# A change to a kernel

A Trainium2 kernel in raw Bass. Each change is traced through the code before it is run; then its result is given, and at the end why.

## The kernel

This version passes the check below. Lines that stand in the diff are not repeated here, as marked.

~~~python
import concourse.bass as bass
from concourse import mybir
from contextlib import ExitStack
P = 128
TABLES = 26
# ... lines 6 to 18 stand in the diff
G_EXT = F + HALF
BANK = 512
def pair_index(i, j):
    return i * F - i * (i + 1) // 2 + (j - i - 1)
def feature_order(table_rows):
    by_size = sorted(range(TABLES), key=lambda t: table_rows[t])
    small = by_size[LOOKED_UP - 1::-1]
# ... lines 26 to 32 stand in the diff
    batch, H1, H2 = dense.shape[0], w1.shape[1], w2.shape[1]
    tiles = batch // P
    pairs = tiles // 2
    H1C, H2C = H1 // P, H2 // P
    PAIRS = F * (F - 1) // 2
    order = feature_order([t.shape[0] for t in tables])
    small = [tables[t] for t in order[GATHERED - 1:]]
# ... lines 40 to 48 stand in the diff
            return ctx.enter_context(nc.sbuf_tensor(name, shape, dt))
        def pb(name, shape):
# ... lines 51 to 72 stand in the diff
        b1_sb = sb("b1_sb", [P, H1C])
# ... lines 74 to 109 stand in the diff
        s_xT = sem("tiles_in_xT")
        s_w1d = sem("w1_dense_summed")
        s_mm = sem("mlp_products")
# ... lines 113 to 137 stand in the diff
        def cols(us):
# ... lines 139 to 252 stand in the diff
                                         xT[0:CHUNK, c, us[0]:us[-1] + 1, :], start=(c == 0), stop=False)
                    last = nc.tensor.matmul(bank, w1d_sb[:, q * P:(q + 1) * P],
                                            xT[:, CHUNKS, us[0]:us[-1] + 1, :], start=False, stop=True)
# ... lines 256 to 262 stand in the diff
            def first_layer(i, us, tiles_before, chunks=range(H1C)):
                for q in chunks:
                    if q == 0:
                        pe.wait_ge(s_xT, 2 * (tiles_before + len(us)))
                    layer(i, us, q)
            def second_layer(i, us):
                for q in range(H1C, H1C + H2C):
# ... lines 270 to 411 stand in the diff
                    act.wait_ge(s_mm, STEPS * i + q + 1)
# ... lines 413 to 473 stand in the diff
    from concourse.bass_utils import run_bass_kernel_spmd
    nc = bacc.Bacc("TRN2", target_bir_lowering=False, num_devices=1)
    arrays = {}
    def dram(name, a):
# ... lines 478 to 492 stand in the diff
    w1 = np.asarray(inputs["W_top1"])
    place = [0] + [t + 1 for t in order]
    rows = np.empty((F_PER_CHUNK, HALF, CHUNKS), np.int64)
    for f in range(F):
        for k in range(1, HALF + 1):
            i, j = sorted((place[f], place[(f + k) % F]))
            rows[f % F_PER_CHUNK, k - 1, f // F_PER_CHUNK] = P + pair_index(i, j)
    w1_pairs = w1[rows.reshape(CHUNK, CHUNKS)]
# ... lines 501 to 507 stand in the diff
    r = run_bass_kernel_spmd(nc, [arrays], core_ids=[0])
    return r.results[0]["out_y"]
~~~

## The check

Each version is built for the chip and then run in the instruction-level simulator with its race detector on. The run must end, and the outputs must be finite and agree with the reference within bounds. A version can fail by a data race, a semaphore race, a deadlock, NaN or inf, wrong values, a read of memory that it has not written, or a refusal by the build. The simulator fills memory that was never written with NaN and refuses most reads of bytes that still belong to an earlier tile.

## Change 1, to the kernel above

~~~diff
--- before.py
+++ after.py
@@ -6,13 +6,17 @@
 F = TABLES + 1
 HALF = F // 2
 QUAD = 32
-FEAT_PITCH = 28
+QUADS = P // QUAD
 GROUP = 4
-LOOKED_UP = 7
+LOOKED_UP = 8
 GATHERED = F - LOOKED_UP
 GROUPS = -(-GATHERED // GROUP)
-LOOK_GROUPS = -(-LOOKED_UP // 2)
+LOOK_GROUPS = LOOKED_UP // 2
+SLOTS = 3
 MARK_SLOTS = 4
+UNIT = 4
+UNITS = QUAD // UNIT
+GRAM_BANKS = 3
 F_PER_CHUNK = 9
 CHUNKS = F // F_PER_CHUNK
 CHUNK = F_PER_CHUNK * HALF
@@ -26,7 +30,7 @@
     return [t for t in range(TABLES) if t not in small] + small
 def row_chunk(rows):
     return max(r for r in range(1, P + 1) if rows % r == 0)
-def tower(nc, dense, ids, ids_in_pairs, row_numbers, tables, eye, w1_pairs, w1, b1, w2, b2, w3, out):
+def tower(nc, dense, ids_by_sample, ids_in_pairs, row_numbers, tables, eye, w1_pairs, w1, b1, w2, b2, w3, out):
     fp32, fp32r, i32 = mybir.dt.float32, mybir.dt.float32r, mybir.dt.int32
     ALU = mybir.AluOpType
     ACT = mybir.ActivationFunctionType
@@ -40,9 +44,8 @@
     R = [row_chunk(t.shape[0]) for t in small]
     N_CHUNKS = [t.shape[0] // r for t, r in zip(small, R)]
     MAX_CHUNKS = max(N_CHUNKS)
-    dense_v = dense.rearrange("(p t) d -> p t d", t=tiles)
-    ids_v = ids.rearrange("(p t) f -> p t f", t=tiles)
-    out_v = out.rearrange("(p t) o -> o p t", t=tiles)
+    HALF_CHUNKS = -(-MAX_CHUNKS // 2)
+    assert LOOKED_UP % 2 == 0 and H1C == 4 and H2C == 2 and GROUPS == 5
     ctx = ExitStack()
     with ctx:
         def sb(name, shape, dt=fp32):
@@ -51,22 +54,20 @@
             return ctx.enter_context(nc.psum_tensor(name, shape, fp32))
         def sem(name):
             return ctx.enter_context(nc.semaphore(name))
-        idx = sb("idx", [P, 2, TABLES], i32)
-        emb = sb("emb", [P, 2, GATHERED, P])
-        raw_then_y = sb("raw_then_y", [P, max(MAX_CHUNKS, tiles) * P])
+        idx = sb("idx", [P, tiles, TABLES], i32)
+        emb = sb("emb", [P, SLOTS, GATHERED * P])
         hi = [sb(f"hi_{s}", [P, N_CHUNKS[s], P], fp32r) for s in range(LOOKED_UP)]
         lo = [sb(f"lo_{s}", [P, N_CHUNKS[s], P], fp32r) for s in range(LOOKED_UP)]
         row_no = sb("row_no", [P, LOOKED_UP, MAX_CHUNKS])
-        id_cols = sb("id_cols", [P, LOOKED_UP, 2 * P], i32)
-        marks = sb("marks", [P, MARK_SLOTS, MAX_CHUNKS, 2 * P], fp32r)
+        id_cols = sb("id_cols", [P, 2, LOOKED_UP, 2 * P], i32)
+        marks = sb("marks", [P, MARK_SLOTS, HALF_CHUNKS, 2 * P], fp32r)
         ident = sb("ident", [P, P])
-        feats = sb("feats", [P, 2, P, FEAT_PITCH])
+        feats = sb("feats", [P, 2, P, QUAD])
+        gram_sb = sb("gram_sb", [P, QUAD, F])
         dots = sb("dots", [P, G_EXT * QUAD])
         pair_dots = sb("pair_dots", [P, 2, F, HALF])
         xT = sb("xT", [P, CHUNKS + 1, 2, P])
         w1p_sb = sb("w1p_sb", [CHUNK, CHUNKS, H1])
-        w1a_sb = sb("w1a_sb", [P, H1])
-        w1b_sb = sb("w1b_sb", [P, H1])
         w1d_sb = sb("w1d_sb", [P, H1])
         w2_sb = sb("w2_sb", [P, H1C, H2])
         w3_sb = sb("w3_sb", [P, H2C])
@@ -74,36 +75,39 @@
         b2_sb = sb("b2_sb", [P, H2C])
         h1T = sb("h1T", [P, H1C, 2 * P])
         h2T = sb("h2T", [P, H2C, 2 * P])
-        places = [raw_then_y[:, 0:MAX_CHUNKS * P].rearrange("p (c d) -> p c d", d=P),
+        y_sb = sb("y_sb", [1, 2, 2 * P])
+        last_slot = emb[:, SLOTS - 1, :]
+        places = [last_slot[:, 0:MAX_CHUNKS * P].rearrange("p (c d) -> p c d", d=P),
                   dots[:, :].rearrange("p (c d) -> p c d", d=P),
                   h1T[:, :, :].rearrange("p c (u d) -> p (c u) d", d=P),
-                  xT[:, :, :, :].rearrange("p c u d -> p (c u) d")]
+                  xT[:, :, :, :].rearrange("p c u d -> p (c u) d"),
+                  last_slot[:, MAX_CHUNKS * P:(MAX_CHUNKS + 8) * P].rearrange("p (c d) -> p c d", d=P)]
         PLACES = len(places)
-        y_sb = raw_then_y[0:1, 0:P * tiles].rearrange("o (p t) -> o p t", t=tiles)
+        w1b_sb = h2T[:, :, :].rearrange("p c n -> p (c n)")
         def waiting(s):
             return places[s % PLACES][0:R[s], 0:N_CHUNKS[s], :]
         flip_ps = pb("flip_ps", [P, 2, GROUP, P])
-        gram_ps = pb("gram_ps", [P, QUAD, QUAD])
+        gram_ps = pb("gram_ps", [P, GRAM_BANKS, BANK])
         pairs_ps = pb("pairs_ps", [P, CHUNKS, P])
         mlp_ps = pb("mlp_ps", [P, 2, BANK])
+        s_idx = [sem("first_idx_loaded"), sem("idx_loaded")]
         s_ident = sem("ident_loaded")
         s_weights = sem("weights_loaded")
-        s_raw = [sem(f"raw_table_loaded_{v}") for v in range(4)]
+        s_raw = [sem(f"raw_table_loaded_{v}") for v in range(PLACES)]
         s_rows = sem("row_numbers_loaded")
-        s_cols = sem("id_columns_loaded")
+        s_cols = [sem(f"id_columns_loaded_{b}") for b in range(2)]
+        s_emb = [[sem(f"gathered_{v}_{k}") for k in range(GROUPS)] for v in range(SLOTS)]
+        s_dense = [sem(f"dense_loaded_{v}") for v in range(SLOTS)]
+        s_pads = sem("feature_pads_zeroed")
         s_hi = sem("tables_hi")
         s_lo = sem("tables_lo")
-        s_marked = sem("tables_marked")
-        s_looked = sem("tables_looked_up")
-        s_idx = [sem(f"idx_loaded_{u}") for u in range(2)]
-        s_emb = [[sem(f"emb_{u}_{k}") for k in range(GROUPS)] for u in range(2)]
-        s_dense = [sem(f"dense_loaded_{u}") for u in range(2)]
-        s_free = sem("load_slots_free")
-        s_open = sem("gather_slots_open")
-        s_zeroed = sem("psum_zeroed")
+        s_marked = sem("half_tables_marked")
+        s_looked = sem("half_tables_looked_up")
         s_flip = sem("groups_flipped")
-        s_kept = [sem("even_groups_kept"), sem("odd_groups_kept")]
-        s_gram = sem("tiles_grammed")
+        s_kept = [sem("even_tiles_groups_kept"), sem("odd_tiles_groups_kept")]
+        s_found = sem("looked_up_groups_kept")
+        s_gram = sem("gram_units_done")
+        s_cut = [sem("gram_quads_kept_by_act"), sem("gram_quads_kept_by_dve")]
         s_blocks = sem("dots_transposed")
         s_unroll = sem("tiles_unrolled")
         s_pairs = sem("tiles_paired")
@@ -113,25 +117,20 @@
         s_act = sem("mlp_activations")
         s_out = sem("out_stored")
         block = ctx.enter_context(nc.Block())
-        turns = []
-        for k in range(max(GROUPS, LOOK_GROUPS)):
-            turns += [("tile0", k)] * (k < GROUPS) + [("look", k)] * (k < LOOK_GROUPS)
-        turns += [("tile1", k) for k in range(GROUPS)]
-        FLIP = [[turns.index((f"tile{u}", k)) for k in range(GROUPS)] for u in range(2)]
-        LOOK = [turns.index(("look", k)) for k in range(LOOK_GROUPS)]
-        PER_PAIR = len(turns)
-        assert PER_PAIR % 2 == 0
-        def kept_before(i, m, bank):
-            return PER_PAIR // 2 * i + (m + 1 - bank) // 2
         def features_in(k):
             return range(GROUP * k, min(GROUP * (k + 1), GATHERED))
-        def looked_in(k):
-            return range(2 * k, min(2 * k + 2, LOOKED_UP))
         def tables_in(k):
             return [f for f in features_in(k) if f]
-        FIRST_BEFORE_LOOK = [[], [], [0], [1]]
-        FIRST_LATER = [2, 3]
-        assert GROUPS == 5 and LOOK_GROUPS == 4 and H1C == 4
+        TURNS = [("look", 0), ("tile0", 0), ("look", 1), ("tile0", 1), ("look", 2), ("tile0", 2),
+                 ("tile0", 3), ("look", 3), ("tile0", 4)] + [("tile1", k) for k in range(GROUPS)]
+        PER_PAIR = len(TURNS)
+        def turn(i, what, k):
+            return PER_PAIR * i + TURNS.index((what, k))
+        def emptied_by(m):
+            i, (what, k) = m // PER_PAIR, TURNS[m % PER_PAIR]
+            if what == "look":
+                return s_found, LOOK_GROUPS * i + k + 1
+            return s_kept[what == "tile1"], GROUPS * i + k + 1
         STEPS = H1C + H2C + 1
         BOTH = range(2)
         LAST = [(pairs - 1 + u, range(u, u + 1)) for u in range(2)]
@@ -139,114 +138,137 @@
             return slice(us[0] * P, (us[-1] + 1) * P)
         @block.sync
         def _(sp):
-            def load_idx(i, u):
-                sp.dma_start(idx[:, u:u + 1, :], ids_v[:, bass.ds(2 * i + u, 1), :]).then_inc(s_idx[u], 16)
-            def load_dense(i, u):
-                sp.dma_start(emb[:, u, 0:1, :], dense_v[:, bass.ds(2 * i + u, 1), :]).then_inc(s_dense[u], 16)
             def load_columns(i):
-                sp.dma_start(id_cols[:, :, :], ids_in_pairs[bass.ds(i, 1), :, :].broadcast_to(
-                    [P, LOOKED_UP, 2 * P])).then_inc(s_cols, 16)
-            load_idx(0, 0)
-            load_idx(0, 1)
+                sp.dma_start(id_cols[:, i % 2, :, :], ids_in_pairs[i:i + 1, :, :].broadcast_to(
+                    [P, LOOKED_UP, 2 * P])).then_inc(s_cols[i % 2], 16)
+            def load_dense(t):
+                sp.dma_start(emb[:, t % SLOTS, 0:P], dense[P * t:P * (t + 1), :]).then_inc(s_dense[t % SLOTS], 16)
+            def load_table(s):
+                sp.dma_start(waiting(s), small[s].rearrange("(p c) d -> p c d", c=N_CHUNKS[s])
+                             ).then_inc(s_raw[s % PLACES], 16)
+            def store(t, round_no):
+                sp.wait_ge(s_act, STEPS * (round_no + 1))
+                sp.dma_start(out[P * t:P * (t + 1), :].rearrange("p o -> o p"),
+                             y_sb[:, (t // 2) % 2, (t % 2) * P:(t % 2 + 1) * P]).then_inc(s_out, 16)
+            sp.dma_start(idx[:, 0, :], ids_by_sample[:, 0, :]).then_inc(s_idx[0], 16)
             load_columns(0)
             sp.dma_start(row_no[:, :, :], row_numbers).then_inc(s_rows, 16)
+            load_table(0)
+            sp.dma_start(idx[:, 1:tiles, :], ids_by_sample[:, 1:tiles, :]).then_inc(s_idx[1], 16)
+            load_table(1)
             sp.dma_start(ident[:, :], eye).then_inc(s_ident, 16)
-            load_dense(0, 0)
-            load_dense(0, 1)
-            for s in range(LOOKED_UP):
+            load_dense(0)
+            load_dense(1)
+            for s in range(2, LOOKED_UP):
                 if s >= PLACES:
                     sp.wait_ge(s_lo, s - PLACES + 1)
-                sp.dma_start(waiting(s), small[s].rearrange("(p c) d -> p c d", c=N_CHUNKS[s])
-                             ).then_inc(s_raw[s % PLACES], 16)
+                load_table(s)
+            load_columns(1)
             sp.dma_start(w1p_sb[:, :, :], w1_pairs).then_inc(s_weights, 16)
-            sp.dma_start(w1a_sb[:, :], w1[0:P, :]).then_inc(s_weights, 16)
-            sp.dma_start(w1b_sb[:, :], w1[P + PAIRS:2 * P + PAIRS, :]).then_inc(s_weights, 16)
+            sp.dma_start(w1d_sb[:, :], w1[0:P, :]).then_inc(s_weights, 16)
+            sp.dma_start(w1b_sb, w1[P + PAIRS:2 * P + PAIRS, :]).then_inc(s_weights, 16)
             sp.dma_start(w2_sb[:, :, :], w2.rearrange("(c p) n -> p c n", p=P)).then_inc(s_weights, 16)
             sp.dma_start(w3_sb[:, :], w3).then_inc(s_weights, 16)
             sp.dma_start(b1_sb[:, :], b1).then_inc(s_weights, 16)
             sp.dma_start(b2_sb[:, :], b2).then_inc(s_weights, 16)
-            with sp.Fori(1, pairs) as i:
-                sp.wait_ge(s_marked, LOOKED_UP * i)
-                sp.sem_inc(s_free, 1)
-                load_columns(i)
-                for u in range(2):
-                    sp.wait_ge(s_flip, GROUPS * (2 * (i - 1) + u + 1))
-                    sp.sem_inc(s_free, 1)
-                    load_idx(i, u)
-                    load_dense(i, u)
-            sp.wait_ge(s_act, 1 + STEPS * (pairs + 1))
-            sp.dma_start(out_v, y_sb[:, :, :]).then_inc(s_out, 16)
-            sp.wait_ge(s_out, 16)
+            sp.wait_ge(s_lo, LOOKED_UP)
+            load_dense(2)
+            for t in range(SLOTS, tiles):
+                sp.wait_ge(s_flip, GROUPS * (t - SLOTS + 1))
+                load_dense(t)
+                i = t // 2
+                if t % 2 == 0 and i + 1 < pairs:
+                    sp.wait_ge(s_marked, 2 * LOOKED_UP * i)
+                    load_columns(i + 1)
+                if t % 2 and i >= 2:
+                    store(2 * (i - 2), i - 2)
+                    store(2 * (i - 2) + 1, i - 2)
+            store(tiles - 4, pairs - 2)
+            store(tiles - 3, pairs - 2)
+            store(tiles - 2, pairs - 1)
+            store(tiles - 1, pairs)
+            sp.wait_ge(s_out, 16 * tiles)
         @block.gpsimd
         def _(pool):
-            def body(i, first):
-                for u in range(2):
-                    pool.wait_ge(s_idx[u], 16 * i + 16)
-                    if not first:
-                        pool.wait_ge(s_flip, GROUPS * (2 * (i - 1) + u + 1))
-                    pool.sem_inc(s_open, 1)
-                    for k in range(GROUPS):
-                        for f in tables_in(k):
-                            nc.gpsimd.indirect_dma_start(
-                                emb[:, u, f, :], None, tables[order[f - 1]][:, :],
-                                bass.IndirectOffsetOnAxis(ap=idx[:, u, order[f - 1]:order[f - 1] + 1], axis=0),
-                            ).then_inc(s_emb[u][k], 16)
-            body(0, True)
-            with pool.Fori(1, pairs) as i:
-                body(i, False)
+            for t in range(tiles):
+                v = t % SLOTS
+                if t < 2:
+                    pool.wait_ge(s_idx[t], 16)
+                if t == SLOTS - 1:
+                    pool.wait_ge(s_lo, LOOKED_UP)
+                if t >= SLOTS:
+                    pool.wait_ge(s_flip, GROUPS * (t - SLOTS + 1))
+                for k in range(GROUPS):
+                    for f in tables_in(k):
+                        nc.gpsimd.indirect_dma_start(
+                            emb[:, v, f * P:(f + 1) * P], None, tables[order[f - 1]][:, :],
+                            bass.IndirectOffsetOnAxis(ap=idx[:, t, order[f - 1]:order[f - 1] + 1], axis=0),
+                        ).then_inc(s_emb[v][k], 16)
         @block.tensor
         def _(pe):
-            def flip(i, u, k, first):
-                m = FLIP[u][k]
-                pe.wait_ge(s_emb[u][k], 16 * len(tables_in(k)) * (i + 1))
+            def await_bank(m):
+                if m >= 2:
+                    pe.wait_ge(*emptied_by(m - 2))
+            def flip(t, k):
+                i, u, v = t // 2, t % 2, t % SLOTS
+                m = turn(i, f"tile{u}", k)
+                await_bank(m)
+                pe.wait_ge(s_emb[v][k], 16 * len(tables_in(k)) * (t // SLOTS + 1))
                 if k == 0:
-                    pe.wait_ge(s_dense[u], 16 * (i + 1))
-                if not first or m >= 2:
-                    pe.wait_ge(s_kept[m % 2], kept_before(i, m, m % 2))
+                    pe.wait_ge(s_dense[v], 16 * (t // SLOTS + 1))
                 for f in features_in(k):
-                    last = nc.tensor.transpose(flip_ps[:, m % 2, f % GROUP, :], emb[:, u, f, :], ident[:, :])
+                    last = nc.tensor.transpose(flip_ps[:, m % 2, f % GROUP, :], emb[:, v, f * P:(f + 1) * P],
+                                               ident[:, :])
                 last.then_inc(s_flip, 1)
-            def look_up(i, k, first):
-                m = LOOK[k]
-                if not first or m >= 2:
-                    pe.wait_ge(s_kept[m % 2], kept_before(i, m, m % 2))
-                for s in looked_in(k):
-                    if first:
+            def look_up(i, k):
+                m = turn(i, "look", k)
+                await_bank(m)
+                for s in (2 * k, 2 * k + 1):
+                    half = N_CHUNKS[s] // 2
+                    if i == 0:
                         pe.wait_ge(s_lo, s + 1)
-                    pe.wait_ge(s_marked, LOOKED_UP * i + s + 1)
-                    for c in range(N_CHUNKS[s]):
-                        for part in (hi, lo):
-                            last = nc.tensor.matmul(
-                                flip_ps[:, m % 2, 2 * (s % 2):2 * (s % 2) + 2, :], part[s][0:R[s], c, :],
-                                marks[0:R[s], s % MARK_SLOTS, c, :], start=(c == 0 and part is hi),
-                                stop=(c == N_CHUNKS[s] - 1 and part is lo))
-                    last.then_inc(s_looked, 1)
-            def gram(i, u, rows, first):
-                if rows[0] == 0:
-                    for bank in range(2):
-                        pe.wait_ge(s_kept[bank], kept_before(i, (FLIP[1][0], PER_PAIR)[u], bank))
-                    if not first or u:
-                        pe.wait_ge(s_blocks, 2 * (2 * i + u))
-                for n in rows:
-                    for j in range(P // QUAD):
-                        row = feats[:, u, QUAD * j + n, 0:F]
-                        last = nc.tensor.matmul(gram_ps[QUAD * j:QUAD * j + F, n, 0:F], row, row,
+                    for x in range(2):
+                        h = 2 * s + x
+                        pe.wait_ge(s_marked, 2 * LOOKED_UP * i + h + 1)
+                        for c in range(half):
+                            for part in (hi, lo):
+                                last = nc.tensor.matmul(
+                                    flip_ps[:, m % 2, 2 * (s % 2):2 * (s % 2) + 2, :],
+                                    part[s][0:R[s], half * x + c, :],
+                                    marks[0:R[s], h % MARK_SLOTS, c, :],
+                                    start=(x == 0 and c == 0 and part is hi),
+                                    stop=(x == 1 and c == half - 1 and part is lo))
+                        last.then_inc(s_looked, 1)
+            def gram(t, n0):
+                u = t % 2
+                if n0 == 0:
+                    pe.wait_ge(s_kept[u], GROUPS * (t // 2 + 1))
+                    pe.wait_ge(s_found, LOOK_GROUPS * (t // 2 + 1))
+                for n in (n0, n0 + 1):
+                    unit = UNITS * t + n
+                    b = unit % GRAM_BANKS
+                    if unit >= GRAM_BANKS:
+                        for engine in range(2):
+                            pe.wait_ge(s_cut[engine], unit - GRAM_BANKS + 1)
+                    for a in range(UNIT):
+                        four = feats[:, u, QUADS * (UNIT * n + a):QUADS * (UNIT * n + a + 1), :]
+                        last = nc.tensor.matmul(gram_ps[:, b, a * QUADS * F:(a + 1) * QUADS * F],
+                                                four.rearrange("d j f -> d (j f)"), four[:, :, 0:F],
                                                 start=True, stop=True)
-                if rows[-1] == QUAD - 1:
                     last.then_inc(s_gram, 1)
-            def pair_rows(i, u, first):
-                pe.wait_ge(s_unroll, 2 * i + u + 1)
-                if not first:
-                    pe.wait_ge(s_xT, 2 * (2 * i + u))
-                rows = pair_dots[:, u, :, :].rearrange("p f k -> p (f k)")
+            def pair_rows(t):
+                pe.wait_ge(s_unroll, t + 1)
+                if t:
+                    pe.wait_ge(s_xT, 2 * t)
+                rows = pair_dots[:, t % 2, :, :].rearrange("p f k -> p (f k)")
                 for c in range(CHUNKS):
                     last = nc.tensor.transpose(pairs_ps[0:CHUNK, c, :], rows[:, CHUNK * c:CHUNK * (c + 1)],
                                                ident[:, :])
                 last.then_inc(s_pairs, 1)
             def layer(i, us, q):
                 bank = mlp_ps[:, q % 2, 0:len(us) * P]
-                if q != 1:
-                    pe.wait_ge(s_act, 1 + STEPS * i + max(q - 1, 0))
+                if q != 1 and (i or q):
+                    pe.wait_ge(s_act, STEPS * i + max(q - 1, 0))
                 if q < H1C:
                     for c in range(CHUNKS):
                         nc.tensor.matmul(bank, w1p_sb[:, c, q * P:(q + 1) * P],
@@ -256,7 +278,7 @@
                 else:
                     for c in range(H1C):
                         if q == H1C:
-                            pe.wait_ge(s_act, 1 + STEPS * i + c + 1)
+                            pe.wait_ge(s_act, STEPS * i + c + 1)
                         last = nc.tensor.matmul(bank, w2_sb[:, c, (q - H1C) * P:(q - H1C + 1) * P],
                                                 h1T[:, c, cols(us)], start=(c == 0), stop=(c == H1C - 1))
                 last.then_inc(s_mm, 1)
@@ -270,142 +292,166 @@
                     layer(i, us, q)
             def third_layer(i, us):
                 for c in range(H2C):
-                    pe.wait_ge(s_act, 1 + STEPS * i + H1C + c + 1)
+                    pe.wait_ge(s_act, STEPS * i + H1C + c + 1)
                     last = nc.tensor.matmul(mlp_ps[0:1, 0, 0:len(us) * P], w3_sb[:, c:c + 1], h2T[:, c, cols(us)],
                                             start=(c == 0), stop=(c == H2C - 1))
                 last.then_inc(s_mm, 1)
-            def tile0_and_look_up(i, first):
-                for k in range(GROUPS):
-                    if k == GROUPS - 1 and not first:
-                        first_layer(i - 1, BOTH, 2 * (i - 1), FIRST_LATER[0:1])
-                    flip(i, 0, k, first)
-                    if not first:
-                        first_layer(i - 1, BOTH, 2 * (i - 1),
-                                    FIRST_BEFORE_LOOK[k] if k < GROUPS - 1 else FIRST_LATER[1:])
-                    if k < LOOK_GROUPS:
-                        look_up(i, k, first)
-                    if k == 0 and not first:
-                        pair_rows(i - 1, 1, False)
-            def gram0_and_flips(i, groups, first):
-                for k in range(groups):
-                    gram(i, 0, range(QUAD * k // groups, QUAD * (k + 1) // groups), first)
-                    flip(i, 1, k, first)
-            def body(i, first):
-                tile0_and_look_up(i, first)
-                gram0_and_flips(i, GROUPS - 1, first)
-                if first:
-                    flip(i, 1, GROUPS - 1, True)
-                    gram(i, 1, range(QUAD), True)
-                    pair_rows(i, 0, True)
-                else:
+            def looking_up(i):
+                before = (i - 1, BOTH, 2 * (i - 1))
+                look_up(i, 0)
+                if i:
+                    pair_rows(2 * i - 1)
+                flip(2 * i, 0)
+                look_up(i, 1)
+                if i == 1:
+                    pe.wait_ge(s_weights, 16 * 7)
+                    pe.wait_ge(s_w1d, 1)
+                if i:
+                    first_layer(*before, range(0, 1))
+                flip(2 * i, 1)
+                if i:
+                    first_layer(*before, range(1, 2))
+                look_up(i, 2)
+                flip(2 * i, 2)
+                if i:
+                    first_layer(*before, range(2, 3))
+                flip(2 * i, 3)
+                look_up(i, 3)
+                if i:
+                    first_layer(*before, range(3, 4))
+                flip(2 * i, 4)
+            pe.wait_ge(s_ident, 16)
+            pe.wait_ge(s_pads, 1)
+            for i in range(pairs):
+                looking_up(i)
+                for n in range(0, UNITS, 2):
+                    gram(2 * i, n)
+                    if n < UNITS - 2:
+                        flip(2 * i + 1, n // 2)
+                if i:
                     second_layer(i - 1, BOTH)
-                    pair_rows(i, 0, False)
-                    flip(i, 1, GROUPS - 1, False)
+                flip(2 * i + 1, 3)
+                if i:
                     third_layer(i - 1, BOTH)
-                    gram(i, 1, range(QUAD), False)
-            def last_pair(i):
-                tile0_and_look_up(i, False)
-                gram0_and_flips(i, GROUPS - 2, False)
-                second_layer(i - 1, BOTH)
-                pair_rows(i, 0, False)
-                third_layer(i - 1, BOTH)
-                flip(i, 1, GROUPS - 2, False)
-                first_layer(*LAST[0], 2 * i, range(H1C // 2))
-                flip(i, 1, GROUPS - 1, False)
-                first_layer(*LAST[0], 2 * i, range(H1C // 2, H1C))
-                gram(i, 1, range(QUAD), False)
-                second_layer(*LAST[0])
-                third_layer(*LAST[0])
-                pair_rows(i, 1, False)
-                first_layer(*LAST[1], 2 * i + 1)
-                second_layer(*LAST[1])
-                third_layer(*LAST[1])
-            pe.wait_ge(s_ident, 16)
-            pe.wait_ge(s_zeroed, 1)
-            body(0, True)
-            pe.wait_ge(s_weights, 16 * 7)
-            pe.wait_ge(s_w1d, 1)
-            with pe.Fori(1, pairs - 1) as i:
-                body(i, False)
-            last_pair(pairs - 1)
-        def keep_flipped(engine, copy, i, u, k):
-            m, n = FLIP[u][k], len(features_in(k))
-            engine.wait_ge(s_flip, GROUPS * (2 * i + u) + k + 1)
+                pair_rows(2 * i)
+                if i == pairs - 1:
+                    first_layer(*LAST[0], 2 * i)
+                flip(2 * i + 1, 4)
+                for n in range(0, UNITS, 2):
+                    gram(2 * i + 1, n)
+            second_layer(*LAST[0])
+            third_layer(*LAST[0])
+            pair_rows(tiles - 1)
+            first_layer(*LAST[1], tiles - 1)
+            second_layer(*LAST[1])
+            third_layer(*LAST[1])
+        def cut(engine, copy, which, t, n):
+            unit = UNITS * t + n
+            engine.wait_ge(s_gram, unit + 1)
+            bank = gram_ps[:, unit % GRAM_BANKS, 0:UNIT * QUADS * F].rearrange(
+                "p (a j g) -> p a j g", a=UNIT, j=QUADS)
+            for j in (2 * which, 2 * which + 1):
+                last = copy(gram_sb[QUAD * j:QUAD * (j + 1), UNIT * n:UNIT * (n + 1), :],
+                            bank[QUAD * j:QUAD * (j + 1), :, j, :])
+            last.then_inc(s_cut[which], 1)
+        def keep_flipped(engine, copy, t, k):
+            u, m, n = t % 2, turn(t // 2, f"tile{t % 2}", k), len(features_in(k))
+            engine.wait_ge(s_flip, GROUPS * t + k + 1)
             copy(feats[:, u, :, GROUP * k:GROUP * k + n],
-                 flip_ps[:, m % 2, 0:n, :].rearrange("d f p -> d p f")).then_inc(s_kept[m % 2], 1)
-        def keep_looked(engine, copy, i, k):
-            m, f, n = LOOK[k], GATHERED + 2 * k, len(looked_in(k))
-            engine.wait_ge(s_looked, LOOKED_UP * i + 2 * k + n)
-            copy(feats[:, :, :, f:f + n].rearrange("d u p f -> d f u p"),
-                 flip_ps[:, m % 2, 0:2 * n, :].rearrange("d (f u) p -> d f u p", u=2)).then_inc(s_kept[m % 2], 1)
+                 flip_ps[:, m % 2, 0:n, :].rearrange("d f p -> d p f")).then_inc(s_kept[u], 1)
         @block.vector
         def _(dve):
-            def unroll(i, u, first=False):
-                dve.wait_ge(s_gram, 2 * i + u + 1)
-                if not first or u:
-                    dve.wait_ge(s_unroll, 2 * i + u)
+            def lay_out(t):
+                for engine in range(2):
+                    dve.wait_ge(s_cut[engine], UNITS * (t + 1))
+                if t:
+                    dve.wait_ge(s_unroll, t)
                 for g0, n in ((0, F), (F, HALF)):
                     nc.vector.transpose(
                         dots[:, g0 * QUAD:(g0 + n) * QUAD].rearrange("p (g f) -> p g f", f=QUAD),
-                        gram_ps[:, :, 0:n].rearrange("p n g -> p g n")).then_inc(s_blocks, 1)
-                dve.wait_ge(s_blocks, 2 * (2 * i + u + 1))
+                        gram_sb[:, :, 0:n].rearrange("p n g -> p g n")).then_inc(s_blocks, 1)
+                dve.wait_ge(s_blocks, 2 * (t + 1))
+                if t >= 2:
+                    dve.wait_ge(s_pairs, t - 1)
                 src = bass.AP(tensor=dots, offset=QUAD, ap=[[G_EXT * QUAD, P], [QUAD + 1, F], [QUAD, HALF]])
-                nc.vector.tensor_copy(pair_dots[:, u, :, :], src).then_inc(s_unroll, 1)
-            def mark(i, s, first):
-                if s == 0:
-                    dve.wait_ge(s_cols, 16 * i + 16)
-                if not (first and s < MARK_SLOTS):
-                    dve.wait_ge(s_looked, LOOKED_UP * i + max(s - MARK_SLOTS + 1, 0))
-                for c in range(N_CHUNKS[s]):
-                    last = nc.vector.tensor_scalar(marks[0:R[s], s % MARK_SLOTS, c, :], id_cols[0:R[s], s, :],
-                                                   row_no[0:R[s], s, c:c + 1], None, ALU.is_equal)
+                nc.vector.tensor_copy(pair_dots[:, t % 2, :, :], src).then_inc(s_unroll, 1)
+            def mark(i, h):
+                s, x = h // 2, h % 2
+                half = N_CHUNKS[s] // 2
+                if h == 0:
+                    dve.wait_ge(s_cols[i % 2], 16 * (i // 2 + 1))
+                g = 2 * LOOKED_UP * i + h
+                if g >= MARK_SLOTS:
+                    dve.wait_ge(s_looked, g - MARK_SLOTS + 1)
+                for c in range(half):
+                    last = nc.vector.tensor_scalar(
+                        marks[0:R[s], h % MARK_SLOTS, c, :], id_cols[0:R[s], i % 2, s, :],
+                        row_no[0:R[s], s, half * x + c:half * x + c + 1], None, ALU.is_equal)
                 last.then_inc(s_marked, 1)
             def split_lo(s):
                 dve.wait_ge(s_hi, s + 1)
                 nc.vector.tensor_tensor(lo[s][0:R[s], :, :], waiting(s), hi[s][0:R[s], :, :].bitcast(fp32),
                                         ALU.subtract).then_inc(s_lo, 1)
-            def keep_even(i, groups):
-                for k in groups:
-                    if FLIP[1][k] % 2 == 0:
-                        keep_flipped(dve, nc.vector.tensor_copy, i, 1, k)
-            def body(i, first, last):
-                if not first:
-                    dve.wait_ge(s_xT, 2 * (2 * i - 1))
-                for k in range(GROUPS):
-                    keep_flipped(dve, nc.vector.tensor_copy, i, 0, k)
-                    for s in MARKS_AFTER[k]:
-                        if first:
-                            split_lo(s)
-                        mark(i, s, first)
-                keep_even(i, range(GROUPS - 2))
-                if last:
-                    unroll(i, 0)
-                keep_even(i, range(GROUPS - 2, GROUPS))
-                if not last:
-                    unroll(i, 0, first)
-                if first:
+            def keep(t, k):
+                keep_flipped(dve, nc.vector.tensor_copy, t, k)
+            def mark_table(i, s):
+                if i == 0:
+                    split_lo(s)
+                mark(i, 2 * s)
+                mark(i, 2 * s + 1)
+            nc.vector.memset(feats[:, :, :, F:QUAD], 0.0).then_inc(s_pads, 1)
+            dve.wait_ge(s_rows, 16)
+            mark_table(0, 0)
+            mark_table(0, 1)
+            for i in range(pairs):
+                if i:
+                    lay_out(2 * i - 1)
+                    dve.wait_ge(s_xT, 2 * (2 * i - 2) + 1)
+                mark_table(i, 2)
+                keep(2 * i, 0)
+                mark_table(i, 3)
+                mark_table(i, 4)
+                keep(2 * i, 1)
+                mark_table(i, 5)
+                if i == 0:
+                    split_lo(6)
+                mark(i, 12)
+                keep(2 * i, 2)
+                mark(i, 13)
+                if i == 0:
+                    split_lo(7)
+                mark(i, 14)
+                keep(2 * i, 3)
+                mark(i, 15)
+                keep(2 * i, 4)
+                for n in range(UNITS):
+                    cut(dve, nc.vector.tensor_copy, 1, 2 * i, n)
+                    if n % 2 and i + 1 < pairs:
+                        mark(i + 1, n // 2)
+                lay_out(2 * i)
+                if i == 0:
                     dve.wait_ge(s_weights, 16 * 7)
-                    nc.vector.tensor_tensor(w1d_sb[:, :], w1a_sb[:, :], w1b_sb[:, :], ALU.add).then_inc(s_w1d, 1)
-                if not last:
-                    for s in range(MARK_SLOTS):
-                        mark(i + 1, s, False)
-                unroll(i, 1)
-            MARKS_AFTER = [[s for s in later if s < LOOKED_UP] for later in ([4], [5, 6], [7], [], [])]
-            nc.vector.memset(gram_ps[:, :, :], 0.0).then_inc(s_zeroed, 1)
-            dve.wait_ge(s_rows, 16)
-            for s in range(MARK_SLOTS):
-                mark(0, s, True)
-                split_lo(s)
-            body(0, True, False)
-            with dve.Fori(1, pairs - 1) as i:
-                body(i, False, False)
-            body(pairs - 1, False, True)
+                    nc.vector.tensor_tensor(w1d_sb[:, :], w1d_sb[:, :], w1b_sb, ALU.add).then_inc(s_w1d, 1)
+                for n in range(UNITS):
+                    cut(dve, nc.vector.tensor_copy, 1, 2 * i + 1, n)
+            lay_out(tiles - 1)
         @block.scalar
         def _(act):
-            def keep_pairs(i, u):
-                act.wait_ge(s_gram, 2 * i + u + 1)
-                nc.scalar.copy(xT[:, CHUNKS, u, :], feats[:, u, :, 0]).then_inc(s_xT, 1)
-                act.wait_ge(s_pairs, 2 * i + u + 1)
+            def keep(t, k):
+                keep_flipped(act, nc.scalar.copy, t, k)
+            def keep_looked(i, k):
+                m, f = turn(i, "look", k), GATHERED + 2 * k
+                act.wait_ge(s_looked, 2 * LOOKED_UP * i + 4 * (k + 1))
+                nc.scalar.copy(feats[:, :, :, f:f + 2].rearrange("d u p f -> d f u p"),
+                               flip_ps[:, m % 2, :, :].rearrange("d (f u) p -> d f u p", u=2)).then_inc(s_found, 1)
+            def keep_pairs(t):
+                u = t % 2
+                act.wait_ge(s_kept[u], GROUPS * (t // 2) + 1)
+                if t >= 2:
+                    act.wait_ge(s_mm, STEPS * (t // 2 - 1) + H1C)
+                nc.scalar.copy(xT[:, CHUNKS, u, :].rearrange("d (j n) -> d j n", j=QUADS),
+                               feats[:, u, :, 0].rearrange("d (n j) -> d j n", j=QUADS)).then_inc(s_xT, 1)
+                act.wait_ge(s_pairs, t + 1)
                 nc.scalar.copy(xT[0:CHUNK, 0:CHUNKS, u, :], pairs_ps[0:CHUNK, :, :]).then_inc(s_xT, 1)
             def activate(i, us, chunks):
                 for q in chunks:
@@ -413,61 +459,58 @@
                     h, b, c = (h1T, b1_sb, q) if q < H1C else (h2T, b2_sb, q - H1C)
                     nc.scalar.activation(h[:, c, cols(us)], mlp_ps[:, q % 2, 0:len(us) * P], ACT.Relu,
                                          bias=b[:, c:c + 1]).then_inc(s_act, 1)
-            def keep_y(i, us, tiles_before):
+            def keep_y(i, us, pair):
                 act.wait_ge(s_mm, STEPS * (i + 1))
-                nc.scalar.copy(y_sb[:, :, bass.ds(tiles_before, len(us))].rearrange("o p u -> o u p"),
-                               mlp_ps[0:1, 0, 0:len(us) * P].rearrange("o (u p) -> o u p", u=len(us))
-                               ).then_inc(s_act, 1)
+                if pair >= 2:
+                    act.wait_ge(s_out, 16 * 2 * (pair - 1))
+                nc.scalar.copy(y_sb[:, pair % 2, cols(us)], mlp_ps[0:1, 0, 0:len(us) * P]).then_inc(s_act, 1)
             FIRST_LAYER, SECOND_LAYER = range(H1C), range(H1C, H1C + H2C)
-            def keep_odd(i, groups):
-                for k in groups:
-                    if FLIP[1][k] % 2:
-                        keep_flipped(act, nc.scalar.copy, i, 1, k)
-            def look_up_and_first_layer(i, first):
-                for k in range(LOOK_GROUPS):
-                    if not first:
-                        activate(i - 1, BOTH, FIRST_BEFORE_LOOK[k])
-                    keep_looked(act, nc.scalar.copy, i, k)
-                    if k == 0 and not first:
-                        keep_pairs(i - 1, 1)
-                if not first:
-                    activate(i - 1, BOTH, FIRST_LATER)
-            def body(i, first):
-                look_up_and_first_layer(i, first)
-                keep_odd(i, range(GROUPS - 1))
-                if first:
-                    keep_odd(i, range(GROUPS - 1, GROUPS))
-                    keep_pairs(i, 0)
-                else:
-                    activate(i - 1, BOTH, SECOND_LAYER)
-                    keep_pairs(i, 0)
-                    keep_odd(i, range(GROUPS - 1, GROUPS))
-                    keep_y(i - 1, BOTH, 2 * (i - 1))
-            def last_pair(i):
-                look_up_and_first_layer(i, False)
-                keep_odd(i, range(GROUPS - 2))
-                activate(i - 1, BOTH, SECOND_LAYER)
-                keep_pairs(i, 0)
-                keep_y(i - 1, BOTH, 2 * (i - 1))
-                keep_odd(i, range(GROUPS - 2, GROUPS - 1))
-                activate(*LAST[0], FIRST_LAYER[:H1C // 2])
-                keep_odd(i, range(GROUPS - 1, GROUPS))
-                activate(*LAST[0], FIRST_LAYER[H1C // 2:])
-                activate(*LAST[0], SECOND_LAYER)
-                keep_y(*LAST[0], 2 * i)
-                keep_pairs(i, 1)
-                activate(*LAST[1], FIRST_LAYER)
-                activate(*LAST[1], SECOND_LAYER)
-                keep_y(*LAST[1], 2 * i + 1)
-            act.sem_inc(s_act, 1)
             for s in range(LOOKED_UP):
                 act.wait_ge(s_raw[s % PLACES], 16 * (s // PLACES + 1))
                 nc.scalar.copy(hi[s][0:R[s], :, :], waiting(s)).then_inc(s_hi, 1)
-            body(0, True)
-            act.wait_ge(s_weights, 16 * 7)
-            with act.Fori(1, pairs - 1) as i:
-                body(i, False)
-            last_pair(pairs - 1)
+                if s == 4:
+                    keep_looked(0, 0)
+                if s == 6:
+                    keep_looked(0, 1)
+            for i in range(pairs):
+                if i:
+                    keep_looked(i, 0)
+                    keep_pairs(2 * i - 1)
+                    keep_looked(i, 1)
+                    if i == 1:
+                        act.wait_ge(s_weights, 16 * 7)
+                    activate(i - 1, BOTH, range(0, 2))
+                keep_looked(i, 2)
+                if i:
+                    activate(i - 1, BOTH, range(2, 3))
+                keep_looked(i, 3)
+                if i:
+                    activate(i - 1, BOTH, range(3, 4))
+                for n in range(UNITS):
+                    cut(act, nc.scalar.copy, 0, 2 * i, n)
+                    if n % 2 and n < UNITS - 1:
+                        keep(2 * i + 1, n // 2)
+                if i:
+                    activate(i - 1, BOTH, SECOND_LAYER)
+                keep(2 * i + 1, 3)
+                if i:
+                    keep_y(i - 1, BOTH, i - 1)
+                keep_pairs(2 * i)
+                if i == pairs - 1:
+                    activate(*LAST[0], FIRST_LAYER)
+                keep(2 * i + 1, 4)
+                for n in range(UNITS):
+                    if n == 0:
+                        act.wait_ge(s_blocks, 2 * (2 * i + 1))
+                    cut(act, nc.scalar.copy, 0, 2 * i + 1, n)
+                if i + 1 < pairs:
+                    act.wait_ge(s_blocks, 2 * (2 * i + 2) - 2)
+            activate(*LAST[0], SECOND_LAYER)
+            keep_y(*LAST[0], pairs - 1)
+            keep_pairs(tiles - 1)
+            activate(*LAST[1], FIRST_LAYER)
+            activate(*LAST[1], SECOND_LAYER)
+            keep_y(*LAST[1], pairs - 1)
 def kernel(**inputs):
     import numpy as np
     import concourse.bacc as bacc
@@ -478,15 +521,17 @@
         a = np.ascontiguousarray(a)
         arrays[name] = a
         return nc.dram_tensor(name, a.shape, mybir.dt.from_np(a.dtype), kind="ExternalInput").ap()
-    dense = dram("dense", inputs["r_dense_features"])
-    ids_a = np.asarray(inputs["ids"])
-    ids = dram("ids", ids_a)
+    dense_a, ids_a = np.asarray(inputs["r_dense_features"]), np.asarray(inputs["ids"])
+    place_in_tile = np.arange(P).reshape(QUADS, QUAD).T.reshape(P)
+    sample = (np.arange(0, dense_a.shape[0], P)[:, None] + place_in_tile).reshape(-1)
+    dense_a, ids_a = dense_a[sample], ids_a[sample]
+    dense = dram("dense", dense_a)
     tables = [dram(f"tbl_{f}", inputs[f"tbl_{f}"]) for f in range(TABLES)]
     order = feature_order([t.shape[0] for t in tables])
     small = order[GATHERED - 1:]
-    pairs = dense.shape[0] // (2 * P)
-    ids_in_pairs = ids_a[:, small].reshape(P, pairs, 2, LOOKED_UP).transpose(1, 3, 2, 0).reshape(
-        pairs, LOOKED_UP, 2 * P)
+    tiles = dense.shape[0] // P
+    ids_by_sample = dram("ids_by_sample", ids_a.reshape(tiles, P, TABLES).transpose(1, 0, 2))
+    ids_in_pairs = ids_a[:, small].reshape(tiles // 2, 2 * P, LOOKED_UP).transpose(0, 2, 1)
     n_chunks = np.array([tables[t].shape[0] // row_chunk(tables[t].shape[0]) for t in small])
     chunk = np.arange(n_chunks.max())
     row_numbers = (np.arange(P)[:, None, None] * n_chunks[:, None] + chunk).astype(np.float32)
@@ -501,7 +546,7 @@
     def columns(a):
         return np.asarray(a).reshape(-1, P).T
     out = nc.dram_tensor("out_y", (dense.shape[0], 1), mybir.dt.float32, kind="ExternalOutput").ap()
-    tower(nc, dense, ids, dram("ids_in_pairs", ids_in_pairs), dram("row_numbers", row_numbers), tables,
+    tower(nc, dense, ids_by_sample, dram("ids_in_pairs", ids_in_pairs), dram("row_numbers", row_numbers), tables,
           dram("eye", np.eye(P, dtype=np.float32)), dram("w1_pairs", w1_pairs),
           dram("w1", w1), dram("b1", columns(inputs["b_top1"])), dram("w2", inputs["W_top2"]),
           dram("b2", columns(inputs["b_top2"])), dram("w3", columns(inputs["W_top3"])), out)
~~~

### Trace

1. The diff in order.
 - Constants: `LOOKED_UP` 7→8, so GATHERED = 27−8 = 19, GROUPS = 5 and LOOK_GROUPS = 4. New: SLOTS = 3, UNITS = 32/4 = 8, GRAM_BANKS = 3.
 - Buffers: `emb` gets three tile slots; `id_cols` two slots; `marks` hold half tables; `feats` pitch is 32; `gram_sb` and `y_sb` are new; `places` has five entries, two of them in emb slot 2; `w1b_sb` lies in `h2T`; `gram_ps` takes three banks.
 - Semaphores: `s_cols`, `s_raw`, `s_emb`, `s_dense` and `s_kept` are split by slot or parity; `s_found` and `s_cut` are new.
 - Turns: a fixed list of 14 per pair.
 - sync, gpsimd: dynamic loops are unrolled, and loads and stores go by tile.
 - tensor: half lookups, four-sample grams, new order of layers.
 - vector, scalar: quads of the gram are cut by both engines; marks and keeps are reordered.
 - Host: samples permuted within each tile.

2. Does the permutation fit the new gram? `four` holds positions 4N..4N+3, with N = 4n+a. Block j of the product lies on partitions 32j.. and columns 27j... `cut` stores it at `gram_sb[32j+f, N, g]`. The 32×32 transposes then put N on partition 32j+N. On the host, `place_in_tile[4N+j]` = 32j+N, so partition 32j+N holds sample 32j+N. The dense part goes through `"d (n j) -> d j n"` and agrees. Output is stored as rows 128t.. in that same order.

3. Do the gram shapes fit? Stationary is 4·32 = 128 columns, moving is 4·27 = 108, and four outputs fill 432 ≤ 512 fp32 of one bank. Pads 27..31 of `feats` are zeroed once (`s_pads`, awaited by PE), and later keeps stop at feature 19+8 = 27. PSUM is 2+3+1+2 = 8 banks with `pairs_ps` in one.

4. Do ACT and DVE collide on a gram bank? `which` 0 reads quads 0 and 1, `which` 1 reads quads 2 and 3. The Trainium skill's PSUM page says that different quadrants of one bank may be accessed at once. PE rewrites a bank only after `s_cut[engine] >= unit - 2` from both engines, which closes it.

5. Flip banks: PER_PAIR = 14 is even, so parity holds across pairs. PE issues look0, t0-0, look1, t0-1, look2, t0-2, t0-3, look3, t0-4, then tile1 0..4, which is TURNS. Bank reuse waits on `emptied_by(m - 2)`. For m = 2 that is `s_found` ≥ 1, from ACT after `hi[4]`; for m = 3 it is `s_kept[0]` ≥ 1, from DVE.

6. Startup, pair 0. DVE marks 0..3 and splits tables 0 and 1. PE's `look_up(0, 0)` needs `s_lo` ≥ 2 and `s_marked` ≥ 4. Mark 4 then needs `s_looked` ≥ 1. `split_lo(5)` needs `hi[5]`, which ACT issues after `keep_looked(0, 0)`, satisfied by that lookup. Mark 15 comes before `keep(0, 4)`, as `look_up(0, 3)` requires. The first pair has no cycle.

7. Aliased places. Slot 2 of `emb` is first gathered at t = 2 behind `pool.wait_ge(s_lo, LOOKED_UP)`, and `load_dense(2)` has the same wait on SP. `split_lo` itself waits on `s_hi`, so ACT's reads are covered. `w1b_sb` takes 512 floats, as `h2T` has 2·256; its reader signals `s_w1d`, awaited by PE before the layer whose results later overwrite `h2T`. Table row counts are not printed, so the even split `N_CHUNKS[s] // 2` cannot be checked.

8. Who loads `id_cols` for each pair? The old loop called `load_columns(i)` for every i from 1 to pairs−1. Now SP issues `load_columns(0)` and `load_columns(1)` explicitly. The rest come from `for t in range(SLOTS, tiles):` with `i = t // 2` and `if t % 2 == 0 and i + 1 < pairs:` then `load_columns(i + 1)`.
 Trips: t = 3 is odd, no load. t = 4 gives i = 2, so columns 3. t = 5 none. t = 6 gives i = 3, so columns 4. Columns 2 would need i = 1, t = 2, and the range begins at 3. Is t = 2 handled apart? The line before the loop is only `load_dense(2)`. No other line loads columns 2.

9. Who needs columns 2? DVE in `mark(i, h)` with h == 0: `dve.wait_ge(s_cols[i % 2], 16 * (i // 2 + 1))`. For i = 2 this is `s_cols[0]` ≥ 32. That semaphore has 16 from columns 0. Its next increment could only be columns 4 at t = 6, behind `sp.wait_ge(s_marked, 2 * LOOKED_UP * i)` = 48, meaning all marks of pairs 0, 1 and 2. DVE has not made a mark of pair 2, so `s_marked` stops at 32. The two wait on each other.

10. Where each engine stops. DVE at pair 1 finishes `cut(..., 2, 1)`, then `n % 2 and i + 1 < pairs` calls `mark(2, 0)` and waits. DVE's cut count is then 16+2 = 18. PE's unit 21 needs `s_cut[1]` ≥ 19 and stops. With eight pairs, for instance, SP at t = 4 passes `s_marked` ≥ 32 and loads columns 3, at t = 5 passes `s_flip` ≥ 15, then `store(0, 0)` waits `s_act` ≥ 7. Those activations need PE's second layer, which comes after the stalled gram. Nothing progresses.

11. Does this depend on the batch? The batch is not printed. With two pairs no columns 2 exist and the fault is absent; with three or more it is certain: at pairs = 3, t = 4 has i+1 = 3, so again nothing raises `s_cols[0]` to 32. The removed code had `pe.Fori(1, pairs - 1)` and `dve.Fori(1, pairs - 1)`, empty at two pairs, and the new code has `if pair >= 2:` and stores for i ≥ 2 in the loop. All of these make sense only with more pairs, so at least three is by far the likelier reading.

12. Remaining places. `y_sb` slots are reused behind `s_out` ≥ 32·(pair−1); the stores of pair pair−2 precede in SP's order, so the count covers them. `s_emb`, `s_dense` and `s_weights` (seven loads, 112) have counts that match. For SBUF, if tables have about eight chunks of 128 floats, the sum is near 198 KB, under 208 KiB.

13. Weighing: the arithmetic, banks and aliases checked here close. The missing `load_columns(2)` leaves DVE waiting for a count that cannot come, on every schedule with three or more pairs. The forecast is a deadlock at the first mark of pair 2; only a batch of two pairs would escape it.

Verdict before the run: it deadlocks (chance of passing: 5 in 100).

### Result

The version deadlocked.

~~~text
DeadlockException: Deadlock detected!
simulate(): machine quiescent with 32 timeline(s) still parked — deadlock:
  core 0 I-1606: parked on SemWait { wait: SyncWait { sync_type: semaphore, id: 141, ant_name: Some("gram_quads_kept_by_dve"), wait_mode: sem_ge_imm, wait_value: Some(19), wait_reg: None }, receive_overhead_ns: 29 }
  core 0 I-4226: parked on SemWait { wait: SyncWait { sync_type: semaphore, id: 110, ant_name: Some("id_columns_loaded_0"), wait_mode: sem_ge_imm, wait_value: Some(32), wait_reg: None }, receive_overhead_ns: 11 }
  core 0 I-483: parked on SemWait { wait: SyncWait { sync_type: semaphore, id: 135, ant_name: Some("groups_flipped"), wait_mode: sem_ge_imm, wait_value: Some(20), wait_reg: None }, receive_overhead_ns: 8 }
  core 0 I-5362: parked on SemWait { wait: SyncWait { sync_type: semaphore, id: 139, ant_name: Some("gram_units_done"), wait_mode: sem_ge_imm, wait_value: Some(22), wait_reg: None }, receive_overhead_ns: 8 }
[cut]
~~~

## Trying a fix

Steps 8 to 10 found this. `id_columns_loaded_0` at 32 is DVE's wait in `mark(2, 0)` for the unissued columns 2; `gram_quads_kept_by_dve` at 19 is PE at unit 21, and `gram_units_done` at 22 is ACT's `cut` of it. Slot 0 is reusable at `s_marked` 16.

~~~diff
--- before.py
+++ after.py
@@ -174,4 +174,7 @@
             sp.wait_ge(s_lo, LOOKED_UP)
             load_dense(2)
+            if pairs > 2:
+                sp.wait_ge(s_marked, 2 * LOOKED_UP)
+                load_columns(2)
             for t in range(SLOTS, tiles):
                 sp.wait_ge(s_flip, GROUPS * (t - SLOTS + 1))
~~~

Columns 2 raise `s_cols[0]` to 32 once the 16 marks of pair 0 no longer read slot 0; those marks need only loads already issued, so no cycle arises. No space is added. The main risk is a hidden fault: `keep_y` waits on one shared `s_out`, and stores of pair - 1 may be in flight beside the counted stores of pair - 2, which a semaphore race report could name. That keeps the chance moderate. Chance of passing: 56 in 100.

The patched version failed with a semaphore race.

~~~text
SemaphoreRace: Activation (I-5566) waits for semaphore $149 out_stored >= 32, which can be met by SP (I-91) (incremented it to 16), SP (I-93) (incremented it to 32) and also by SP (I-101) (incremented it to 48), SP (I-103) (incremented it to 64): on hardware the wait may pass after either.
~~~

### A second try, on top of the first

The first fault is gone: the run reaches another one that it hid. In `keep_y`, pair 2 makes ACT wait for `out_stored` >= 32·(2−1) = 32. SP's increments to 16 and 32 likely are tiles 0 and 1, those to 48 and 64 tiles 2 and 3. `store(2, 1)` waits only for `s_act` >= 14, raised by `keep_y` of pair 1, which waits on no store. So its increment is ordered neither after ACT's wait nor after the counted increments; SP's issue order does not order completions, contrary to step 12. Change 1 set this off with two `y_sb` slots behind one `s_out`. A repair must count each slot alone: the next store of a slot then follows the `keep_y` that waited. Both waits and the store's increment need the split.

~~~diff
--- before.py
+++ after.py
@@ -116,5 +116,5 @@
         s_mm = sem("mlp_products")
         s_act = sem("mlp_activations")
-        s_out = sem("out_stored")
+        s_out = [sem(f"out_stored_{b}") for b in range(2)]
         block = ctx.enter_context(nc.Block())
         def features_in(k):
@@ -150,5 +150,5 @@
                 sp.wait_ge(s_act, STEPS * (round_no + 1))
                 sp.dma_start(out[P * t:P * (t + 1), :].rearrange("p o -> o p"),
-                             y_sb[:, (t // 2) % 2, (t % 2) * P:(t % 2 + 1) * P]).then_inc(s_out, 16)
+                             y_sb[:, (t // 2) % 2, (t % 2) * P:(t % 2 + 1) * P]).then_inc(s_out[(t // 2) % 2], 16)
             sp.dma_start(idx[:, 0, :], ids_by_sample[:, 0, :]).then_inc(s_idx[0], 16)
             load_columns(0)
@@ -191,5 +191,6 @@
             store(tiles - 2, pairs - 1)
             store(tiles - 1, pairs)
-            sp.wait_ge(s_out, 16 * tiles)
+            for b in range(2):
+                sp.wait_ge(s_out[b], 32 * ((pairs + 1 - b) // 2))
         @block.gpsimd
         def _(pool):
@@ -466,5 +467,5 @@
                 act.wait_ge(s_mm, STEPS * (i + 1))
                 if pair >= 2:
-                    act.wait_ge(s_out, 16 * 2 * (pair - 1))
+                    act.wait_ge(s_out[pair % 2], 32 * (pair // 2))
                 nc.scalar.copy(y_sb[:, pair % 2, cols(us)], mlp_ps[0:1, 0, 0:len(us) * P]).then_inc(s_act, 1)
             FIRST_LAYER, SECOND_LAYER = range(H1C), range(H1C, H1C + H2C)
~~~

At pair p the slot's count is 32·(p // 2), all its earlier stores; its next store needs `s_act` past `keep_y` of p. For the last pair, `store(tiles - 2, ...)` follows the first half's wait, so its increment also follows the counted ones. The final waits add up to 16·`tiles`. One semaphore is added. A further hidden race or wrong values remain possible, but the other slot counts recount cleanly. Chance of passing: 84 in 100.

The patched version passed the check.

The run confirms the patched version under this check; it was not run on a chip. The first try's run showed the deadlock gone, and this one the reported race. The patch cures both, and its added wait orders nothing new before `load_dense(3)`: `s_flip` ≥ 5 already lies behind `look_up(0, 3)`, which needs `s_marked` ≥ 16. The second try's "A repair must count each slot alone" is too strict: with one `s_out`, SP could instead wait for the stores of one pair before it issues those of the next, which orders the later increments after the counted ones. Columns 2 could also be loaded after it. The guard `if pairs > 2:` and the final waits were not tested alone.

## Why change 1 failed

The rule comes from the code: a wait ends only if something raises its semaphore to the value. No instruction could do so here, so a chip would hang too (not run). Before the change, `sp.Fori(1, pairs)` issued one `load_columns(i)` for every later pair.

The second fault has another rule: an increment that a `wait_ge` did not count is safe when it is ordered after the wait or after the increments that the wait counted; one of equal size that is ordered after neither, as here, can stand in for a counted one. Before the change, SP stored the whole output once at the end, and ACT waited on no store.

The trace in hindsight. The forecast was right, and steps 8 and 9 decided it by the real cause.

Step 12 is false: "the stores of pair pair−2 precede in SP's order, so the count covers them". The run after the first try reported a semaphore race there, and the patched version counts each `y_sb` slot alone. The Trainium skill's DMA page asks for one semaphore per in-flight slot.

The first result settles step 11's doubt about the batch: a wait for 20 flips, 5·(6 − 3 + 1), belongs to t = 6, so there are at least four pairs. Step 12's space sum and step 7's even split rest on unprinted table sizes.

To carry over. When per-pair loads move from a dynamic loop into an unrolled tile loop with a parity test and hand-issued first loads, list which load each trip issues and match the list against every wait on its semaphore. When a buffer gets two slots behind one semaphore, check as well that every increment a wait did not count, such as one from the other slot's store, is ordered after the wait or after the increments that the wait counted.
